# A change to a kernel

A Trainium2 kernel in Tile for eight cores. Each change is traced through the code before it is run; then its result is given, and at the end why.

## The inputs

From the reference program:

~~~python
kernel_name = 'mk_adj_ffn_d1_adj_r2_e09bed'
~~~

The reference program's inputs, by name, type and shape, before any split over the cores:

~~~text
x: bfloat16 [128, 128, 256]
adj: bfloat16 [128, 128]
L0_gnn_Wq: bfloat16 [256, 256]
L0_gnn_bq: bfloat16 [256]
L0_gnn_Wk: bfloat16 [256, 256]
L0_gnn_bk: bfloat16 [256]
L0_gnn_Wv: bfloat16 [256, 256]
L0_gnn_bv: bfloat16 [256]
L0_gnn_Wo: bfloat16 [256, 256]
L0_gnn_bo: bfloat16 [256]
L0_ffn_Wg: bfloat16 [256, 8]
L0_ffn_bg: bfloat16 [8]
L0_ffn_W1: bfloat16 [8, 256, 384]
L0_ffn_b1: bfloat16 [8, 384]
L0_ffn_W2: bfloat16 [8, 384, 256]
L0_ffn_b2: bfloat16 [8, 256]
~~~

## The kernel

This version passes the check below.

~~~python
import numpy as np
import concourse.bass as bass
from concourse import mybir
BF = mybir.dt.bfloat16
HF = mybir.dt.float16
F32 = mybir.dt.float32
I32 = mybir.dt.int32
U32 = mybir.dt.uint32
ALU = mybir.AluOpType
AF = mybir.ActivationFunctionType
AX = mybir.AxisListType
NB, D, NE, HID = 16, 256, 8, 384
SCALE = float(1.0 / np.sqrt(32.0))
DEN_SCALE = 2.0 ** -14
NSEG = 2
TPS = NB // NSEG
CAP = TPS * 128
BS = 256
NBLK = (2 * CAP - NE) // BS + NE
CAPS = CAP + BS
ROWS = NE * CAPS + BS
def input_shard_spec():
    return {"x": (("core_a", "core_b", "hbm"), None, None)}
def kernel(tc, ins, outs):
    import contextlib
    nc = tc.nc
    out = outs[0]
    g = lambda n: ins["L0_" + n]
    with contextlib.ExitStack() as st:
        st.enter_context(nc.allow_low_precision(reason="integer-valued indices and counts"))
        cst = st.enter_context(tc.sbuf_pool(name="cst", bufs=1))
        wk = st.enter_context(tc.sbuf_pool(name="wk", bufs=2))
        fk = st.enter_context(tc.sbuf_pool(name="fk", bufs=3))
        ast = st.enter_context(contextlib.ExitStack())
        pa = ast.enter_context(tc.psum_pool(name="pa", bufs=1))
        psc = pa.tile([128, 4, 2, 2, 128], F32, name="psc")
        pq = [pa.tile([128, 512], F32, name=f"pq{i}") for i in range(2)]
        pxp = pa.tile([128, 2, D], F32, name="pxp")
        ptp = pa.tile([128, 2, 512], HF, name="ptp")
        prr = pq[1][:, 256:512]
        x_sb = cst.tile([128, NB, D], BF, name="x_sb")
        wq = cst.tile([128, 2, D], BF, name="wq")
        wkk = cst.tile([128, 2, D], BF, name="wkk")
        wv = cst.tile([128, 2, D], BF, name="wv")
        wo = cst.tile([128, 2, D], BF, name="wo")
        wg = cst.tile([128, 2, NE], BF, name="wg")
        w1 = cst.tile([128, NE * 2 * HID], BF, name="w1")
        w2 = cst.tile([128, NE * 3 * D], BF, name="w2")
        adj = cst.tile([128, 128], BF, name="adj")
        brow = cst.tile([8, 128], BF, name="brow")
        b1r = cst.tile([NE, HID], BF, name="b1r")
        bo_row = cst.tile([1, D], BF, name="bo_row")
        bg_row = cst.tile([128, NE], BF, name="bg_row")
        xr = ins["x"].rearrange("b t d -> t b d")
        nc.sync.dma_start(out=x_sb[:, 0:2, :], in_=xr[:, 0:2, :])
        nc.scalar.dma_start(out=wq[:], in_=g("gnn_Wq").rearrange("(c p) n -> p c n", p=128))
        nc.sync.dma_start(out=x_sb[:, 2:4, :], in_=xr[:, 2:4, :])
        nc.scalar.dma_start(out=wkk[:], in_=g("gnn_Wk").rearrange("(c p) n -> p c n", p=128))
        nc.sync.dma_start(out=brow[0:2, :], in_=g("gnn_bq").rearrange("(c p) -> c p", p=128))
        nc.sync.dma_start(out=brow[2:4, :], in_=g("gnn_bk").rearrange("(c p) -> c p", p=128))
        nc.sync.dma_start(out=brow[4:6, :], in_=g("gnn_bv").rearrange("(c p) -> c p", p=128))
        nc.scalar.dma_start(out=adj[:], in_=ins["adj"][:, :])
        nc.scalar.dma_start(out=wv[:], in_=g("gnn_Wv").rearrange("(c p) n -> p c n", p=128))
        nc.scalar.dma_start(out=wo[:], in_=g("gnn_Wo").rearrange("(c p) n -> p c n", p=128))
        nc.sync.dma_start(out=bo_row[:], in_=g("gnn_bo").rearrange("(o n) -> o n", o=1))
        nc.sync.dma_start(out=wg[:], in_=g("ffn_Wg").rearrange("(c p) n -> p c n", p=128))
        nc.gpsimd.dma_start(out=bg_row[:], in_=g("ffn_bg").rearrange("(o n) -> o n", o=1).to_broadcast([128, NE]))
        nc.sync.dma_start(out=x_sb[:, 4:8, :], in_=xr[:, 4:8, :])
        nc.sync.dma_start(out=b1r[:], in_=g("ffn_b1")[:, :])
        for k in range(2, 4):
            nc.sync.dma_start(out=x_sb[:, 4 * k:4 * k + 4, :], in_=xr[:, 4 * k:4 * k + 4, :])
        b2all = cst.tile([128, NE * D], BF, name="b2all")
        zt = cst.tile([128, 2 * D], HF, name="zt")
        nc.vector.memset(zt[:].bitcast(F32), 0.0)
        zin = zt[:].rearrange("p (a d) -> p a d", a=2)
        xg = [nc.dram_tensor(f"xg{s}", (ROWS, D), HF) for s in range(NSEG)]
        yg = [nc.dram_tensor(f"yg{s}", (NBLK * BS, D), HF) for s in range(NSEG)]
        def late_loads(dep):
            nc.gpsimd.tensor_copy(w1[:, 0:1], dep)
            nc.gpsimd.tensor_copy(w2[:, 0:1], dep)
            nc.gpsimd.tensor_copy(b2all[:, 0:1], dep)
            for s in range(NSEG):
                nc.sync.dma_start(out=xg[s][NE * CAPS:ROWS, :].rearrange("(p a) d -> p a d", a=2), in_=zin)
            nc.sync.dma_start(out=w1[:].rearrange("p (e c n) -> p e c n", e=NE, c=2), in_=g("ffn_W1").rearrange("e (c p) n -> p e c n", p=128))
            nc.sync.dma_start(out=w2[:].rearrange("p (e c n) -> p e c n", e=NE, c=3), in_=g("ffn_W2").rearrange("e (c p) n -> p e c n", p=128))
            nc.sync.dma_start(out=b2all[:], in_=g("ffn_b2").rearrange("(o e) n -> o (e n)", o=1).to_broadcast([128, NE * D]))
        idh = cst.tile([128, 128], HF, name="idh")
        idb = cst.tile([128, 128], BF, name="idb")
        nc.gpsimd.memset(idb[:], 1.0)
        nc.gpsimd.affine_select(out=idb[:], in_=idb[:], pattern=[[-1, 128]], compare_op=ALU.is_equal,
                                fill=0.0, base=0, channel_multiplier=1)
        nc.vector.tensor_copy(idh[:], idb[:])
        mhalf = cst.tile([128, 4], F32, name="mhalf")
        nc.gpsimd.memset(mhalf[:], -0.5)
        row1 = cst.tile([128, 128], HF, name="row1")
        nc.gpsimd.memset(row1[:], 0.0)
        nc.gpsimd.memset(row1[0:1, :], 1.0)
        bo_f = cst.tile([128, D], HF, name="bo_f")
        nc.gpsimd.memset(bo_f[:], 0.0)
        mb = cst.tile([128, 128], BF, name="mb")
        big = 1e9 / SCALE
        nc.vector.tensor_scalar(out=mb[:], in0=adj[:], scalar1=big, scalar2=-big, op0=ALU.mult, op1=ALU.add)
        ones_h = cst.tile([128, 128], HF, name="ones_h")
        nc.gpsimd.memset(ones_h[:], 1.0)
        tri = cst.tile([128, 128], HF, name="tri")
        nc.gpsimd.affine_select(out=tri[:], in_=ones_h[:], pattern=[[1, 128]], compare_op=ALU.is_gt,
                                fill=0.0, base=0, channel_multiplier=-1)
        iota_e = cst.tile([128, NE], F32, name="iota_e")
        iota_i = cst.tile([128, 64], I32, name="iota_i")
        nc.gpsimd.iota(iota_i[:, 0:NE], pattern=[[1, NE]], base=0, channel_multiplier=0)
        nc.vector.tensor_copy(iota_e[:], iota_i[:, 0:NE])
        iota_b = cst.tile([128, NBLK], F32, name="iota_b")
        nc.gpsimd.iota(iota_i[:, 8:8 + NBLK], pattern=[[1, NBLK]], base=0, channel_multiplier=0)
        nc.vector.tensor_copy(iota_b[:], iota_i[:, 8:8 + NBLK])
        iota_p = cst.tile([128, 1], F32, name="iota_p")
        nc.gpsimd.iota(iota_i[:, 40:41], pattern=[[1, 1]], base=0, channel_multiplier=1)
        nc.vector.tensor_copy(iota_p[:], iota_i[:, 40:41])
        ebase = cst.tile([128, NE], F32, name="ebase")
        nc.vector.tensor_scalar(out=ebase[:], in0=iota_e[:], scalar1=float(CAPS), scalar2=None, op0=ALU.mult)
        b256 = cst.tile([128, NBLK], F32, name="b256")
        nc.vector.tensor_scalar(out=b256[:], in0=iota_b[:], scalar1=float(BS), scalar2=None, op0=ALU.mult)
        i256 = cst.tile([128, CAP // BS], F32, name="i256")
        nc.vector.tensor_scalar(out=i256[:], in0=iota_b[:, 0:CAP // BS], scalar1=float(BS), scalar2=None, op0=ALU.mult)
        le8 = cst.tile([128, NE, NE], F32, name="le8")
        nc.vector.tensor_tensor(out=le8[:], in0=iota_e[:].unsqueeze(1).to_broadcast([128, NE, NE]),
                                in1=iota_e[:].unsqueeze(2).to_broadcast([128, NE, NE]), op=ALU.is_le)
        bT = cst.tile([128, 8], F32, name="bT")
        tb = ptp[:, 0, :].bitcast(BF)
        nc.tensor.transpose(tb[:, 0:6], brow[0:6, :], idb[0:6, 0:6])
        nc.vector.tensor_copy(bT[:, 0:6], tb[:, 0:6])
        bvT = cst.tile([128, 2], BF, name="bvT")
        nc.vector.tensor_copy(bvT[:], tb[:, 4:6])
        pb = pq[0]
        for c in range(2):
            nc.tensor.matmul(pb[0:1, 0:D], bvT[:, c:c + 1], wo[:, c, :], start=(c == 0), stop=(c == 1))
        nc.vector.tensor_tensor(out=bo_f[0:1, :], in0=pb[0:1, 0:D], in1=bo_row[:], op=ALU.add)
        x1 = cst.tile([128, NB, D], F32, name="x1")
        oh = cst.tile([128, NB, 2, NE], HF, name="oh")
        posi = cst.tile([128, NB, 2], I32, name="posi")
        gidx = cst.tile([128, NB, 2], I32, name="gidx")
        gt = cst.tile([128, NB, 2], F32, name="gt")
        mxs = cst.tile([128, NB, 8], F32, name="mxs")
        xn = cst.tile([128, NB, D], HF, name="xn")
        v = cst.tile([128, 8, 8, 33], HF, name="v")
        nc.gpsimd.memset(v[:, :, :, 32:33], DEN_SCALE)
        def rstd(mv, n, nm):
            rs = wk.tile([128, n], F32, name="rs" + nm)
            ve = wk.tile([128, n], F32, name="ve" + nm)
            nc.vector.tensor_scalar(out=ve[:], in0=mv[:, :, 1], scalar1=1e-5, scalar2=None, op0=ALU.add)
            nc.gpsimd.tensor_tensor(out=rs[:], in0=ve[:], in1=mhalf[:, 0:n], op=ALU.pow)
            return rs
        def ln1(q):
            stt = wk.tile([128, 4, 6], F32, name="stta")
            mv = wk.tile([128, 4, 2], F32, name="mva")
            for j in range(4):
                nc.vector.bn_stats(out=stt[:, j, :], in_=x_sb[:, 4 * q + j, :])
                nc.vector.bn_aggr(out=mv[:, j, :], in_=stt[:, j, :])
            rs = rstd(mv, 4, "a")
            for j in range(4):
                nc.vector.tensor_scalar(out=xn[:, 4 * q + j, :], in0=x_sb[:, 4 * q + j, :], scalar1=mv[:, j, 0:1],
                                        scalar2=rs[:, j:j + 1], op0=ALU.subtract, op1=ALU.mult)
        tpc = [0]
        def tpslot():
            tpc[0] ^= 1
            return ptp[:, tpc[0], :]
        qkv = {}
        pqc = [0]
        def qkv_group(q):
            xnT = wk.tile([128, 2, 512], HF, name="xnT")
            qT = wk.tile([128, 2, 512], HF, name="qT")
            kT = wk.tile([128, 2, 512], HF, name="kT")
            qkv[q] = (qT, kT)
            def tr():
                for c in range(2):
                    tp = tpslot()
                    for j in range(4):
                        nc.tensor.transpose(tp[:, 128 * j:128 * j + 128], xn[:, 4 * q + j, 128 * c:128 * c + 128], idh[:])
                    nc.vector.tensor_copy(xnT[:, c, :], tp)
            def proj_qk(w, dst, b0):
                for c in range(2):
                    for k in range(2):
                        nc.tensor.matmul(pq[0][:], w[:, k, 128 * c:128 * c + 128], xnT[:, k, :], start=(k == 0), stop=(k == 1))
                    nc.scalar.activation(dst[:, c, :], pq[0][:], AF.Identity, bias=bT[:, b0 + c:b0 + c + 1])
            def proj_v():
                for j in range(4):
                    po = pq[1][:, 0:256]
                    for k in range(2):
                        nc.tensor.matmul(po, xnT[:, k, 128 * j:128 * j + 128], wv[:, k, :],
                                         start=(k == 0), stop=(k == 1), skip_group_check=True)
                    nc.scalar.copy(v[:, 4 * (q % 2) + j, :, 0:32], po.rearrange("p (h d) -> p h d", h=8))
            return [tr, lambda: proj_qk(wq, qT, 0), lambda: proj_qk(wkk, kT, 2), proj_v]
        Es = {}
        def scores(n):
            qT, kT = qkv[n // 4]
            t0, hb = 128 * (n % 4), n % 2
            for r in range(4):
                nc.tensor.matmul(psc[:, r, hb], mb[:], idb[:].unsqueeze(1).to_broadcast([128, 2, 128]),
                                 start=True, stop=False, skip_group_check=True)
            for c in range(2):
                for r in range(4):
                    nc.tensor.matmul(psc[:, r, hb, c, :], kT[32 * r:32 * r + 32, c, t0:t0 + 128],
                                     qT[32 * r:32 * r + 32, c, t0:t0 + 128], start=False,
                                     stop=(c == 1), skip_group_check=True)
            E_ = wk.tile([128, 4, 2, 128], BF, name="E_", bufs=3)
            nc.scalar.activation(E_[:], psc[:, :, hb], AF.Exp, scale=SCALE)
            Es[n] = E_
        ans = {}
        def attnv(n):
            E_ = Es.pop(n)
            hb = n % 2
            nm = psc[:, :, hb].rearrange("p r c n -> p r (c n)")[:, :, 0:66].rearrange("p r (c d) -> p r c d", c=2)
            for c in range(2):
                for r in range(4):
                    nc.tensor.matmul(nm[:, r, c, :], E_[:, r, c, :], v[:, n % 8, 4 * c + r, :], start=True, stop=True, skip_group_check=True)
            rec = wk.tile([128, 4, 2], F32, name="rec")
            nc.vector.reciprocal(rec[:], nm[:, :, :, 32])
            an = wk.tile([128, 2, 4, 32], HF, name="an", bufs=3)
            nc.vector.tensor_scalar(out=rec[:], in0=rec[:], scalar1=DEN_SCALE, scalar2=None, op0=ALU.mult)
            nc.vector.tensor_tensor(out=an[:].rearrange("p c r d -> p r c d"), in0=nm[:, :, :, 0:32],
                                    in1=rec[:].unsqueeze(3).to_broadcast([128, 4, 2, 32]), op=ALU.mult)
            ans[n] = an
        xn2s = {}
        def proj(n):
            an = ans.pop(n)
            tp = tpslot()[:, 0:256].rearrange("p (c n) -> p c n", c=2)
            for c in range(2):
                nc.tensor.transpose(tp[:, c, :], an[:, c].rearrange("p h d -> p (h d)"), idh[:])
            aT = wk.tile([128, 2, 128], HF, name="aT")
            nc.vector.tensor_copy(aT[:], tp)
            xp = pxp[:, n % 2, :]
            nc.tensor.matmul(xp, idb[:], x_sb[:, n, :], start=True, stop=False, skip_group_check=True)
            nc.tensor.matmul(xp, row1[:], bo_f[:], start=False, stop=False, skip_group_check=True)
            for c in range(2):
                nc.tensor.matmul(xp, aT[:, c, :], wo[:, c, :], start=False, stop=(c == 1), skip_group_check=True)
            nc.scalar.copy(x1[:, n, :], xp)
            if n % 2 == 0:
                xn2s["mv"] = wk.tile([128, 2, 2], F32, name="mvb")
            mv = xn2s["mv"]
            stt = wk.tile([128, 6], F32, name="sttb")
            nc.vector.bn_stats(out=stt[:], in_=xp)
            nc.vector.bn_aggr(out=mv[:, n % 2, :], in_=stt[:])
            if n % 2 == 1:
                rs = rstd(mv, 2, "b")
                xn2 = wk.tile([128, 2, D], HF, name="xn2", bufs=4)
                for j in range(2):
                    nc.vector.tensor_scalar(out=xn2[:, j, :], in0=x1[:, n - 1 + j, :], scalar1=mv[:, j, 0:1],
                                            scalar2=rs[:, j:j + 1], op0=ALU.subtract, op1=ALU.mult)
                xn2s[n // 2] = xn2
        acc_prev = [None]
        def route(u):
            t = 2 * u
            seg = t // TPS
            xn2 = xn2s.pop(u)
            tp = tpslot().rearrange("p (c j n) -> p c j n", c=2, j=2)
            for c in range(2):
                for j in range(2):
                    nc.tensor.transpose(tp[:, c, j, :], xn2[:, j, 128 * c:128 * c + 128], idh[:])
            xn2T = wk.tile([128, 2, 256], HF, name="xn2T")
            nc.vector.tensor_copy(xn2T[:], tp.rearrange("p c j n -> p c (j n)"))
            rp = prr[:, 0:16].rearrange("p (j e) -> p j e", j=2)
            for j in range(2):
                for c in range(2):
                    nc.tensor.matmul(rp[:, j, :], xn2T[:, c, 128 * j:128 * j + 128], wg[:, c, :],
                                     start=(c == 0), stop=(c == 1), skip_group_check=True)
            s = wk.tile([128, 2, NE], F32, name="s")
            nc.vector.tensor_tensor(out=s[:], in0=rp, in1=bg_row[:].unsqueeze(1).to_broadcast([128, 2, NE]), op=ALU.add)
            ix = wk.tile([128, 2, 8], U32, name="ix")
            for j in range(2):
                nc.vector.max(out=mxs[:, t + j, :], in_=s[:, j, :])
                nc.vector.max_index(out=ix[:, j, :], in_max=mxs[:, t + j, :], in_values=s[:, j, :])
            ixf = wk.tile([128, 2, 2], F32, name="ixf")
            nc.vector.tensor_copy(ixf[:], ix[:, :, 0:2])
            nc.vector.tensor_tensor(out=oh[:, t:t + 2], in0=iota_e[:].unsqueeze(1).unsqueeze(1).to_broadcast([128, 2, 2, NE]),
                                    in1=ixf[:].unsqueeze(3).to_broadcast([128, 2, 2, NE]), op=ALU.is_equal)
            A = wk.tile([128, 2, NE], HF, name="A")
            nc.vector.tensor_tensor(out=A[:], in0=oh[:, t:t + 2, 0, :], in1=oh[:, t:t + 2, 1, :], op=ALU.add)
            rk = prr[:, 16:32].rearrange("p (j e) -> p j e", j=2)
            first = t % TPS == 0
            for j in range(2):
                nc.tensor.matmul(rk[:, j, :], tri[:], A[:, j, :], start=True, stop=(first and j == 0), skip_group_check=True)
                if not first:
                    nc.tensor.matmul(rk[:, j, :], ones_h[:], acc_prev[0][:], start=False, stop=(j == 0), skip_group_check=True)
                if j == 1:
                    nc.tensor.matmul(rk[:, j, :], ones_h[:], A[:, 0, :], start=False, stop=True, skip_group_check=True)
            acc = wk.tile([128, NE], HF, name="acc", bufs=3)
            nc.gpsimd.tensor_tensor(out=acc[:], in0=A[:, 0, :], in1=A[:, 1, :], op=ALU.add)
            if not first:
                nc.gpsimd.tensor_tensor(out=acc[:], in0=acc[:], in1=acc_prev[0][:], op=ALU.add)
            acc_prev[0] = acc
            rkb = wk.tile([128, 2, NE], F32, name="rkb")
            nc.vector.tensor_tensor(out=rkb[:], in0=rk, in1=ebase[:].unsqueeze(1).to_broadcast([128, 2, NE]), op=ALU.add)
            tmp = wk.tile([128, 2, 2, NE], F32, name="tmp")
            nc.vector.tensor_tensor(out=tmp[:], in0=oh[:, t:t + 2], in1=rkb[:].unsqueeze(2).to_broadcast([128, 2, 2, NE]), op=ALU.mult)
            nc.vector.tensor_reduce(out=posi[:, t:t + 2, :], in_=tmp[:], axis=AX.X, op=ALU.add)
            for j in range(2):
                for k in range(2):
                    inst = nc.gpsimd.indirect_dma_start(
                        out=xg[seg][:, :], out_offset=bass.IndirectOffsetOnAxis(ap=posi[:, t + j, k:k + 1], axis=0),
                        in_=xn2[:, j, :], in_offset=None)
                    tc.declare_no_dep(inst.ins, group=f"sc{seg}", reason="scatters write distinct rows")
                    tc.add_to_no_dep_group(f"sc{seg}", inst.ins)
        def gates(seg):
            a, b = seg * TPS, (seg + 1) * TPS
            d12 = wk.tile([128, TPS], F32, name="d12")
            nc.vector.tensor_tensor(out=d12[:], in0=mxs[:, a:b, 1], in1=mxs[:, a:b, 0], op=ALU.subtract)
            ge = wk.tile([128, TPS], F32, name="ge")
            nc.scalar.activation(ge[:], d12[:], AF.Exp)
            gp = wk.tile([128, TPS], F32, name="gp")
            nc.vector.tensor_scalar(out=gp[:], in0=ge[:], scalar1=1.0, scalar2=None, op0=ALU.add)
            nc.vector.reciprocal(gt[:, a:b, 0], gp[:])
            nc.vector.tensor_tensor(out=gt[:, a:b, 1], in0=gt[:, a:b, 0], in1=ge[:], op=ALU.mult)
        def table(seg):
            cp = prr[:, 32:40]
            nc.tensor.matmul(cp, ones_h[:], acc_prev[0][:], start=True, stop=True, skip_group_check=True)
            pofs = wk.tile([1, NE], I32, name="pofs")
            nc.vector.tensor_tensor(out=pofs[:], in0=cp[0:1], in1=ebase[0:1], op=ALU.add)
            _, pads = nc.values_load_multi_w_load_instructions(pofs[0:1, :], engines=[mybir.EngineType.SP], min_val=0, max_val=NE * CAPS)
            for e in range(NE):
                inst = nc.sync.dma_start(out=xg[seg][bass.ds(pads[e], BS), :].rearrange("(p a) d -> p a d", a=2), in_=zin)
                tc.declare_no_dep(inst.ins, group=f"sc{seg}", reason="pad rows lie past the scattered rows")
                tc.add_to_no_dep_group(f"sc{seg}", inst.ins)
            n256 = CAP // BS
            gtm = wk.tile([128, NE, n256], F32, name="gtm")
            nc.vector.tensor_tensor(out=gtm[:], in0=cp.unsqueeze(2).to_broadcast([128, NE, n256]),
                                    in1=i256[:].unsqueeze(1).to_broadcast([128, NE, n256]), op=ALU.is_gt)
            nbk = wk.tile([128, NE], F32, name="nbk")
            nc.vector.tensor_reduce(out=nbk[:], in_=gtm[:], axis=AX.X, op=ALU.add)
            lm = wk.tile([128, NE, NE], F32, name="lm")
            nc.vector.tensor_tensor(out=lm[:], in0=le8[:], in1=nbk[:].unsqueeze(1).to_broadcast([128, NE, NE]), op=ALU.mult)
            ends = wk.tile([128, NE], F32, name="ends")
            nc.vector.tensor_reduce(out=ends[:], in_=lm[:], axis=AX.X, op=ALU.add)
            geb = wk.tile([128, NBLK, NE], F32, name="geb")
            nc.vector.tensor_tensor(out=geb[:], in0=iota_b[:].unsqueeze(2).to_broadcast([128, NBLK, NE]),
                                    in1=ends[:].unsqueeze(1).to_broadcast([128, NBLK, NE]), op=ALU.is_ge)
            ebk = wk.tile([128, NBLK], F32, name="ebk")
            nc.vector.tensor_reduce(out=ebk[:], in_=geb[:], axis=AX.X, op=ALU.add)
            voff = wk.tile([128, NE], F32, name="voff")
            nc.vector.tensor_scalar(out=voff[:], in0=nbk[:], scalar1=-float(BS), scalar2=float(CAPS), op0=ALU.mult, op1=ALU.add)
            nc.vector.tensor_tensor(out=geb[:], in0=geb[:], in1=voff[:].unsqueeze(1).to_broadcast([128, NBLK, NE]), op=ALU.mult)
            off = wk.tile([128, NBLK], F32, name="off")
            nc.vector.tensor_reduce(out=off[:], in_=geb[:], axis=AX.X, op=ALU.add)
            nc.vector.tensor_tensor(out=off[:], in0=off[:], in1=b256[:], op=ALU.add)
            tbl = wk.tile([1, 3, NBLK], I32, name="tbl")
            nc.vector.tensor_scalar(out=tbl[:, 0, :], in0=off[0:1, :], scalar1=float(NE * CAPS), scalar2=None, op0=ALU.min)
            nc.vector.tensor_scalar(out=tbl[:, 1, :], in0=ebk[0:1, :], scalar1=float(NE - 1), scalar2=768.0, op0=ALU.min, op1=ALU.mult)
            nc.vector.tensor_scalar(out=tbl[:, 2, :], in0=ebk[0:1, :], scalar1=float(NE - 1), scalar2=float(D), op0=ALU.min, op1=ALU.mult)
            ohb = wk.tile([NE, NBLK], BF, name="ohb")
            nc.vector.tensor_scalar(out=ohb[:], in0=ebk[0:NE, :], scalar1=iota_p[0:NE, :], scalar2=None, op0=ALU.is_equal)
            bps = prr[:, 48:48 + 3 * NBLK].rearrange("p (c b) -> p c b", c=3)
            for c in range(3):
                nc.tensor.matmul(bps[:, c, :], b1r[:, 128 * c:128 * c + 128], ohb[:], start=True, stop=True, skip_group_check=True)
            bias = wk.tile([128, 3, NBLK], F32, name="bias")
            nc.vector.tensor_copy(bias[:], bps)
            dl = wk.tile([128, NE], F32, name="dl")
            nc.vector.tensor_tensor(out=dl[:], in0=ends[:], in1=nbk[:], op=ALU.subtract)
            nc.vector.scalar_tensor_tensor(out=dl[:], in0=dl[:], scalar=float(BS), in1=ebase[:], op0=ALU.mult, op1=ALU.subtract)
            a, b = seg * TPS, (seg + 1) * TPS
            dm = wk.tile([128, TPS, 2, NE], F32, name="dm")
            nc.vector.tensor_tensor(out=dm[:], in0=oh[:, a:b], in1=dl[:].unsqueeze(1).unsqueeze(1).to_broadcast([128, TPS, 2, NE]), op=ALU.mult)
            dr = wk.tile([128, TPS, 2], F32, name="dr")
            nc.vector.tensor_reduce(out=dr[:], in_=dm[:], axis=AX.X, op=ALU.add)
            nc.vector.tensor_tensor(out=gidx[:, a:b, :], in0=dr[:], in1=posi[:, a:b, :], op=ALU.add)
            _, offs = nc.values_load_multi_w_load_instructions(tbl[0:1, 0, :], engines=[mybir.EngineType.SP], min_val=0, max_val=NE * CAPS)
            _, wofs = nc.values_load_multi_w_load_instructions(tbl[0:1, 1, :], engines=[mybir.EngineType.PE], min_val=0, max_val=(NE - 1) * 768)
            _, eids = nc.values_load_multi_w_load_instructions(tbl[0:1, 2, :], engines=[mybir.EngineType.DVE], min_val=0, max_val=(NE - 1) * D)
            return offs, wofs, eids, bias
        def block(seg, b, offs, wofs, eids, bias):
            xb = fk.tile([128, 2, D], HF, name="xb", bufs=5)
            nc.sync.dma_start(out=xb[:], in_=xg[seg][bass.ds(offs[b], BS), :].rearrange("(j p) d -> p j d", p=128))
            tp = pf.tile([128, 2, 2, 128], HF, name="tpb")
            for c in range(2):
                for j in range(2):
                    nc.tensor.transpose(tp[:, c, j, :], xb[:, j, 128 * c:128 * c + 128], idh[:])
            xT = fk.tile([128, 2, 256], HF, name="xT")
            nc.vector.tensor_copy(xT[:], tp[:].rearrange("p c j n -> p c (j n)"))
            hT = fk.tile([128, 3, 256], HF, name="hT")
            ps = pf.tile([128, 4, 256], F32, name="ps1")
            for c in range(3):
                for k in range(2):
                    nc.tensor.matmul(ps[:, c, :], w1[:, bass.ds(wofs[b] + (k * HID + 128 * c), 128)], xT[:, k, :],
                                     start=(k == 0), stop=(k == 1))
                nc.scalar.activation(hT[:, c, :], ps[:, c, :], AF.Gelu, bias=bias[:, c, b:b + 1])
            yp = pf.tile([128, 2, D], F32, name="yp")
            for j in range(2):
                for c in range(3):
                    nc.tensor.matmul(yp[:, j, :], hT[:, c, 128 * j:128 * j + 128], w2[:, bass.ds(wofs[b] + c * D, D)],
                                     start=(c == 0), stop=(c == 2))
            yb = fk.tile([128, 2, D], HF, name="yb")
            nc.vector.tensor_tensor(out=yb[:], in0=yp[:], in1=b2all[:, bass.ds(eids[b], D)].unsqueeze(1).to_broadcast([128, 2, D]), op=ALU.add)
            nc.sync.dma_start(out=yg[seg][BS * b:BS * b + BS, :].rearrange("(j p) d -> p j d", p=128), in_=yb[:])
        def combine(q):
            seg = 4 * q // TPS
            ob = fk.tile([128, 4, D], BF, name="ob", bufs=4)
            for j in range(4):
                t = 4 * q + j
                ys = []
                for k in range(2):
                    y = fk.tile([128, D], HF, name=f"y{k}")
                    nc.gpsimd.indirect_dma_start(out=y[:], out_offset=None, in_=yg[seg][:, :],
                                                 in_offset=bass.IndirectOffsetOnAxis(ap=gidx[:, t, k:k + 1], axis=0))
                    ys.append(y)
                nc.vector.scalar_tensor_tensor(out=x1[:, t, :], in0=ys[0][:], scalar=gt[:, t, 0:1], in1=x1[:, t, :],
                                               op0=ALU.mult, op1=ALU.add)
                nc.vector.scalar_tensor_tensor(out=ob[:, j, :], in0=ys[1][:], scalar=gt[:, t, 1:2], in1=x1[:, t, :],
                                               op0=ALU.mult, op1=ALU.add)
            dst = cst.tile([128, 8, 4, D], BF, name=f"ev{q}")
            with tc.collective(replica_groups=[list(range(8))], shared_outs=[dst[:]], sems=1) as cc:
                (recv,) = cc.sems
                cc.remote_dma_broadcast_einops(dst[:], ob[:], remote_sem=recv, repeat="R p j f -> S p R j f")
                cc.wait_inc(recv, 16, acquire=[dst[:]])
            for r in range(8):
                eng = nc.sync if r % 2 == 0 else nc.scalar
                eng.dma_start(out=out[16 * r + 4 * q:16 * r + 4 * q + 4].rearrange("b t d -> t b d"), in_=dst[:, r])
        ln1(0)
        late = []
        for f in qkv_group(0):
            f()
        late_loads(qkv[0][0][:, 0, 0:1])
        for q in range(1, 4):
            ln1(q)
        scores(0)
        tabs = []
        pend = []
        for n in range(NB):
            if n % 4 == 0 and n < 12:
                pend = qkv_group(n // 4 + 1)
            if n >= 1:
                proj(n - 1)
            attnv(n)
            if n < NB - 1:
                if (n + 1) % 4 == 0:
                    while pend:
                        pend.pop(0)()
                scores(n + 1)
            if n % 2 == 0 and n >= 2:
                route(n // 2 - 1)
                if n % TPS == 0:
                    gates(n // TPS - 1)
                    tabs.append(table(n // TPS - 1))
            if pend:
                pend.pop(0)()
        proj(NB - 1)
        route(NB // 2 - 1)
        gates(NSEG - 1)
        tabs.append(table(NSEG - 1))
        ast.close()
        pf = st.enter_context(tc.psum_pool(name="pf", bufs=2, reuse_waits="tile"))
        for b in range(NBLK):
            block(0, b, *tabs[0])
        for q in range(2):
            combine(q)
        for b in range(NBLK):
            block(1, b, *tabs[1])
        for q in range(2, 4):
            combine(q)
~~~

## The check

Each version is built for the chip and then run in the instruction-level simulator with its race detector on. The run must end, and the outputs must be finite and agree with the reference within bounds. A version can fail by a data race, a semaphore race, a deadlock, NaN or inf, wrong values, a read of memory that it has not written, or a refusal by the build. The simulator fills memory that was never written with NaN and refuses most reads of bytes that still belong to an earlier tile. Tile gives a tile its slot at its first write; tiles of one tag take their slots in the order in which the code first writes them, while other ready work may be reordered; a deadlock over slots is found when the kernel is built.

## Change 1, to the kernel above

~~~diff
--- before.py
+++ after.py
@@ -36,7 +36,9 @@
         psc = pa.tile([128, 4, 2, 2, 128], F32, name="psc")
         pq = [pa.tile([128, 512], F32, name=f"pq{i}") for i in range(2)]
         pxp = pa.tile([128, 2, D], F32, name="pxp")
-        ptp = pa.tile([128, 2, 512], HF, name="ptp")
+        ptt = pa.tile([128, 2, 512], HF, name="ptt")
+        ptp = ptt[:, 0, :]
+        pta = ptt[:, 1, :].rearrange("p (a n) -> p a n", a=2)
         prr = pq[1][:, 256:512]
         x_sb = cst.tile([128, NB, D], BF, name="x_sb")
         wq = cst.tile([128, 2, D], BF, name="wq")
@@ -125,7 +127,7 @@
         nc.vector.tensor_tensor(out=le8[:], in0=iota_e[:].unsqueeze(1).to_broadcast([128, NE, NE]),
                                 in1=iota_e[:].unsqueeze(2).to_broadcast([128, NE, NE]), op=ALU.is_le)
         bT = cst.tile([128, 8], F32, name="bT")
-        tb = ptp[:, 0, :].bitcast(BF)
+        tb = ptp.bitcast(BF)
         nc.tensor.transpose(tb[:, 0:6], brow[0:6, :], idb[0:6, 0:6])
         nc.vector.tensor_copy(bT[:, 0:6], tb[:, 0:6])
         bvT = cst.tile([128, 2], BF, name="bvT")
@@ -149,46 +151,43 @@
             nc.vector.tensor_scalar(out=ve[:], in0=mv[:, :, 1], scalar1=1e-5, scalar2=None, op0=ALU.add)
             nc.gpsimd.tensor_tensor(out=rs[:], in0=ve[:], in1=mhalf[:, 0:n], op=ALU.pow)
             return rs
-        def ln1(q):
-            stt = wk.tile([128, 4, 6], F32, name="stta")
-            mv = wk.tile([128, 4, 2], F32, name="mva")
+        mv1, rs1 = {}, {}
+        def ln1_stats(n):
+            q, j = n // 4, n % 4
+            if j == 0:
+                mv1[q] = wk.tile([128, 4, 2], F32, name="mva", bufs=3)
+            stt = wk.tile([128, 6], F32, name="stta")
+            nc.vector.bn_stats(out=stt[:], in_=x_sb[:, n, :])
+            nc.vector.bn_aggr(out=mv1[q][:, j, :], in_=stt[:])
+            if j == 3:
+                rs1[q] = rstd(mv1[q], 4, "a")
+        def ln1_apply(q):
             for j in range(4):
-                nc.vector.bn_stats(out=stt[:, j, :], in_=x_sb[:, 4 * q + j, :])
-                nc.vector.bn_aggr(out=mv[:, j, :], in_=stt[:, j, :])
-            rs = rstd(mv, 4, "a")
-            for j in range(4):
-                nc.vector.tensor_scalar(out=xn[:, 4 * q + j, :], in0=x_sb[:, 4 * q + j, :], scalar1=mv[:, j, 0:1],
-                                        scalar2=rs[:, j:j + 1], op0=ALU.subtract, op1=ALU.mult)
-        tpc = [0]
-        def tpslot():
-            tpc[0] ^= 1
-            return ptp[:, tpc[0], :]
+                nc.vector.tensor_scalar(out=xn[:, 4 * q + j, :], in0=x_sb[:, 4 * q + j, :], scalar1=mv1[q][:, j, 0:1],
+                                        scalar2=rs1[q][:, j:j + 1], op0=ALU.subtract, op1=ALU.mult)
         qkv = {}
-        pqc = [0]
         def qkv_group(q):
             xnT = wk.tile([128, 2, 512], HF, name="xnT")
             qT = wk.tile([128, 2, 512], HF, name="qT")
             kT = wk.tile([128, 2, 512], HF, name="kT")
             qkv[q] = (qT, kT)
-            def tr():
-                for c in range(2):
-                    tp = tpslot()
-                    for j in range(4):
-                        nc.tensor.transpose(tp[:, 128 * j:128 * j + 128], xn[:, 4 * q + j, 128 * c:128 * c + 128], idh[:])
-                    nc.vector.tensor_copy(xnT[:, c, :], tp)
-            def proj_qk(w, dst, b0):
-                for c in range(2):
+            def tr(c):
+                for j in range(4):
+                    nc.tensor.transpose(ptp[:, 128 * j:128 * j + 128], xn[:, 4 * q + j, 128 * c:128 * c + 128], idh[:])
+                nc.vector.tensor_copy(xnT[:, c, :], ptp)
+            def proj_qk(w, dst, b0, c):
+                for k in range(2):
+                    nc.tensor.matmul(pq[0][:], w[:, k, 128 * c:128 * c + 128], xnT[:, k, :], start=(k == 0), stop=(k == 1))
+                nc.scalar.activation(dst[:, c, :], pq[0][:], AF.Identity, bias=bT[:, b0 + c:b0 + c + 1])
+            def proj_v(jj):
+                for j in range(2):
                     for k in range(2):
-                        nc.tensor.matmul(pq[0][:], w[:, k, 128 * c:128 * c + 128], xnT[:, k, :], start=(k == 0), stop=(k == 1))
-                    nc.scalar.activation(dst[:, c, :], pq[0][:], AF.Identity, bias=bT[:, b0 + c:b0 + c + 1])
-            def proj_v():
-                for j in range(4):
-                    po = pq[1][:, 0:256]
-                    for k in range(2):
-                        nc.tensor.matmul(po, xnT[:, k, 128 * j:128 * j + 128], wv[:, k, :],
-                                         start=(k == 0), stop=(k == 1), skip_group_check=True)
-                    nc.scalar.copy(v[:, 4 * (q % 2) + j, :, 0:32], po.rearrange("p (h d) -> p h d", h=8))
-            return [tr, lambda: proj_qk(wq, qT, 0), lambda: proj_qk(wkk, kT, 2), proj_v]
+                        nc.tensor.matmul(pq[0][:, D * j:D * j + D], xnT[:, k, 128 * (2 * jj + j):128 * (2 * jj + j) + 128], wv[:, k, :],
+                                         start=(k == 0), stop=(k == 1))
+                vs = 4 * (q % 2) + 2 * jj
+                nc.scalar.copy(v[:, vs:vs + 2, :, 0:32], pq[0][:].rearrange("p (j h d) -> p j h d", j=2, h=8))
+            return [lambda: tr(0), lambda: tr(1), lambda: proj_qk(wq, qT, 0, 0), lambda: proj_qk(wq, qT, 0, 1),
+                    lambda: proj_qk(wkk, kT, 2, 0), lambda: proj_qk(wkk, kT, 2, 1), lambda: proj_v(0), lambda: proj_v(1)]
         Es = {}
         def scores(n):
             qT, kT = qkv[n // 4]
@@ -219,54 +218,68 @@
             nc.vector.tensor_tensor(out=an[:].rearrange("p c r d -> p r c d"), in0=nm[:, :, :, 0:32],
                                     in1=rec[:].unsqueeze(3).to_broadcast([128, 4, 2, 32]), op=ALU.mult)
             ans[n] = an
-        xn2s = {}
-        def proj(n):
+        mv2s, xn2s, rss, aTs = {}, {}, {}, {}
+        def proj_t(n):
             an = ans.pop(n)
-            tp = tpslot()[:, 0:256].rearrange("p (c n) -> p c n", c=2)
+            tp = pta[:, n % 2, :].rearrange("p (c n) -> p c n", c=2)
             for c in range(2):
                 nc.tensor.transpose(tp[:, c, :], an[:, c].rearrange("p h d -> p (h d)"), idh[:])
             aT = wk.tile([128, 2, 128], HF, name="aT")
             nc.vector.tensor_copy(aT[:], tp)
+            aTs[n] = aT
             xp = pxp[:, n % 2, :]
             nc.tensor.matmul(xp, idb[:], x_sb[:, n, :], start=True, stop=False, skip_group_check=True)
             nc.tensor.matmul(xp, row1[:], bo_f[:], start=False, stop=False, skip_group_check=True)
+        def proj_o(n):
+            aT = aTs.pop(n)
+            xp = pxp[:, n % 2, :]
             for c in range(2):
                 nc.tensor.matmul(xp, aT[:, c, :], wo[:, c, :], start=False, stop=(c == 1), skip_group_check=True)
             nc.scalar.copy(x1[:, n, :], xp)
+        def ln2_stats(n):
+            xp = pxp[:, n % 2, :]
             if n % 2 == 0:
-                xn2s["mv"] = wk.tile([128, 2, 2], F32, name="mvb")
-            mv = xn2s["mv"]
+                mv2s[n // 2] = wk.tile([128, 2, 2], F32, name="mvb")
+            mv = mv2s[n // 2]
             stt = wk.tile([128, 6], F32, name="sttb")
             nc.vector.bn_stats(out=stt[:], in_=xp)
             nc.vector.bn_aggr(out=mv[:, n % 2, :], in_=stt[:])
             if n % 2 == 1:
-                rs = rstd(mv, 2, "b")
-                xn2 = wk.tile([128, 2, D], HF, name="xn2", bufs=4)
-                for j in range(2):
-                    nc.vector.tensor_scalar(out=xn2[:, j, :], in0=x1[:, n - 1 + j, :], scalar1=mv[:, j, 0:1],
-                                            scalar2=rs[:, j:j + 1], op0=ALU.subtract, op1=ALU.mult)
-                xn2s[n // 2] = xn2
-        acc_prev = [None]
-        def route(u):
-            t = 2 * u
-            seg = t // TPS
-            xn2 = xn2s.pop(u)
-            tp = tpslot().rearrange("p (c j n) -> p c j n", c=2, j=2)
+                rss[n // 2] = rstd(mv, 2, "b")
+        def ln2_apply(u):
+            mv, rs = mv2s.pop(u), rss.pop(u)
+            xn2 = wk.tile([128, 2, D], HF, name="xn2", bufs=4)
+            for j in range(2):
+                nc.vector.tensor_scalar(out=xn2[:, j, :], in0=x1[:, 2 * u + j, :], scalar1=mv[:, j, 0:1],
+                                        scalar2=rs[:, j:j + 1], op0=ALU.subtract, op1=ALU.mult)
+            xn2s[u] = xn2
+        def route_t(u):
+            xn2 = xn2s[u]
+            tp = ptp.rearrange("p (c j n) -> p c j n", c=2, j=2)
             for c in range(2):
                 for j in range(2):
                     nc.tensor.transpose(tp[:, c, j, :], xn2[:, j, 128 * c:128 * c + 128], idh[:])
             xn2T = wk.tile([128, 2, 256], HF, name="xn2T")
             nc.vector.tensor_copy(xn2T[:], tp.rearrange("p c j n -> p c (j n)"))
+            xn2s[u, "T"] = xn2T
+        def route_r(u):
+            xn2T = xn2s.pop((u, "T"))
             rp = prr[:, 0:16].rearrange("p (j e) -> p j e", j=2)
             for j in range(2):
                 for c in range(2):
                     nc.tensor.matmul(rp[:, j, :], xn2T[:, c, 128 * j:128 * j + 128], wg[:, c, :],
                                      start=(c == 0), stop=(c == 1), skip_group_check=True)
+        acc_prev = [None]
+        As = {}
+        def route_top(u):
+            t = 2 * u
+            rp = prr[:, 0:16].rearrange("p (j e) -> p j e", j=2)
             s = wk.tile([128, 2, NE], F32, name="s")
             nc.vector.tensor_tensor(out=s[:], in0=rp, in1=bg_row[:].unsqueeze(1).to_broadcast([128, 2, NE]), op=ALU.add)
             ix = wk.tile([128, 2, 8], U32, name="ix")
             for j in range(2):
                 nc.vector.max(out=mxs[:, t + j, :], in_=s[:, j, :])
+            for j in range(2):
                 nc.vector.max_index(out=ix[:, j, :], in_max=mxs[:, t + j, :], in_values=s[:, j, :])
             ixf = wk.tile([128, 2, 2], F32, name="ixf")
             nc.vector.tensor_copy(ixf[:], ix[:, :, 0:2])
@@ -274,6 +287,10 @@
                                     in1=ixf[:].unsqueeze(3).to_broadcast([128, 2, 2, NE]), op=ALU.is_equal)
             A = wk.tile([128, 2, NE], HF, name="A")
             nc.vector.tensor_tensor(out=A[:], in0=oh[:, t:t + 2, 0, :], in1=oh[:, t:t + 2, 1, :], op=ALU.add)
+            As[u] = A
+        def route_rank(u):
+            t = 2 * u
+            A = As.pop(u)
             rk = prr[:, 16:32].rearrange("p (j e) -> p j e", j=2)
             first = t % TPS == 0
             for j in range(2):
@@ -287,18 +304,23 @@
             if not first:
                 nc.gpsimd.tensor_tensor(out=acc[:], in0=acc[:], in1=acc_prev[0][:], op=ALU.add)
             acc_prev[0] = acc
+        def route_pos(u):
+            t = 2 * u
+            rk = prr[:, 16:32].rearrange("p (j e) -> p j e", j=2)
             rkb = wk.tile([128, 2, NE], F32, name="rkb")
             nc.vector.tensor_tensor(out=rkb[:], in0=rk, in1=ebase[:].unsqueeze(1).to_broadcast([128, 2, NE]), op=ALU.add)
             tmp = wk.tile([128, 2, 2, NE], F32, name="tmp")
             nc.vector.tensor_tensor(out=tmp[:], in0=oh[:, t:t + 2], in1=rkb[:].unsqueeze(2).to_broadcast([128, 2, 2, NE]), op=ALU.mult)
             nc.vector.tensor_reduce(out=posi[:, t:t + 2, :], in_=tmp[:], axis=AX.X, op=ALU.add)
-            for j in range(2):
-                for k in range(2):
-                    inst = nc.gpsimd.indirect_dma_start(
-                        out=xg[seg][:, :], out_offset=bass.IndirectOffsetOnAxis(ap=posi[:, t + j, k:k + 1], axis=0),
-                        in_=xn2[:, j, :], in_offset=None)
-                    tc.declare_no_dep(inst.ins, group=f"sc{seg}", reason="scatters write distinct rows")
-                    tc.add_to_no_dep_group(f"sc{seg}", inst.ins)
+        def scatter(u, j):
+            t = 2 * u
+            seg = t // TPS
+            for k in range(2):
+                inst = nc.gpsimd.indirect_dma_start(
+                    out=xg[seg][:, :], out_offset=bass.IndirectOffsetOnAxis(ap=posi[:, t + j, k:k + 1], axis=0),
+                    in_=xn2s[u][:, j, :], in_offset=None)
+                tc.declare_no_dep(inst.ins, group=f"sc{seg}", reason="scatters write distinct rows")
+                tc.add_to_no_dep_group(f"sc{seg}", inst.ins)
         def gates(seg):
             a, b = seg * TPS, (seg + 1) * TPS
             d12 = wk.tile([128, TPS], F32, name="d12")
@@ -361,6 +383,8 @@
             nc.vector.tensor_reduce(out=dr[:], in_=dm[:], axis=AX.X, op=ALU.add)
             nc.vector.tensor_tensor(out=gidx[:, a:b, :], in0=dr[:], in1=posi[:, a:b, :], op=ALU.add)
             _, offs = nc.values_load_multi_w_load_instructions(tbl[0:1, 0, :], engines=[mybir.EngineType.SP], min_val=0, max_val=NE * CAPS)
+            return offs, tbl, bias
+        def table_regs(offs, tbl, bias):
             _, wofs = nc.values_load_multi_w_load_instructions(tbl[0:1, 1, :], engines=[mybir.EngineType.PE], min_val=0, max_val=(NE - 1) * 768)
             _, eids = nc.values_load_multi_w_load_instructions(tbl[0:1, 2, :], engines=[mybir.EngineType.DVE], min_val=0, max_val=(NE - 1) * D)
             return offs, wofs, eids, bias
@@ -411,41 +435,70 @@
             for r in range(8):
                 eng = nc.sync if r % 2 == 0 else nc.scalar
                 eng.dma_start(out=out[16 * r + 4 * q:16 * r + 4 * q + 4].rearrange("b t d -> t b d"), in_=dst[:, r])
-        ln1(0)
-        late = []
-        for f in qkv_group(0):
+        for n in range(4):
+            ln1_stats(n)
+        ln1_apply(0)
+        ms = st.enter_context(contextlib.ExitStack())
+        ms.enter_context(tc.manual_schedule(engines={mybir.EngineType.PE, mybir.EngineType.Activation, mybir.EngineType.DVE, mybir.EngineType.Pool}))
+        for i, f in enumerate(qkv_group(0)):
             f()
-        late_loads(qkv[0][0][:, 0, 0:1])
-        for q in range(1, 4):
-            ln1(q)
+            if i == 1:
+                late_loads(qkv[0][0][:, 0, 0:1])
+            if 2 <= i < 6:
+                ln1_stats(i + 2)
         scores(0)
+        ln1_apply(1)
         tabs = []
         pend = []
-        for n in range(NB):
-            if n % 4 == 0 and n < 12:
+        LAST = NB + 5
+        for n in range(LAST):
+            if n % 4 == 0 and n // 4 + 1 < 4:
+                if n // 4 + 1 >= 2:
+                    ln1_apply(n // 4 + 1)
                 pend = qkv_group(n // 4 + 1)
-            if n >= 1:
-                proj(n - 1)
-            attnv(n)
-            if n < NB - 1:
-                if (n + 1) % 4 == 0:
-                    while pend:
-                        pend.pop(0)()
-                scores(n + 1)
-            if n % 2 == 0 and n >= 2:
-                route(n // 2 - 1)
-                if n % TPS == 0:
-                    gates(n // TPS - 1)
-                    tabs.append(table(n // TPS - 1))
+            odd = n % 2 == 1
+            if n < NB:
+                attnv(n)
+            m = n - 1
+            if m < NB and m >= 0:
+                proj_t(m)
+            u = (n - 3) // 2
+            if odd and 0 <= u < NB // 2:
+                ln2_apply(u)
             if pend:
                 pend.pop(0)()
-        proj(NB - 1)
-        route(NB // 2 - 1)
-        gates(NSEG - 1)
-        tabs.append(table(NSEG - 1))
+            if m < NB and m >= 0:
+                proj_o(m)
+            if odd and 0 <= u < NB // 2:
+                route_t(u)
+            u2 = (n - 4) // 2
+            if not odd and 0 <= u2 < NB // 2:
+                route_top(u2)
+            if m < NB and m >= 0:
+                ln2_stats(m)
+            if n + 1 < NB:
+                scores(n + 1)
+            if n + 8 < NB:
+                ln1_stats(n + 8)
+            if pend:
+                pend.pop(0)()
+            if odd and 0 <= u < NB // 2:
+                route_r(u)
+            if not odd and 0 <= u2 < NB // 2:
+                route_rank(u2)
+                route_pos(u2)
+                scatter(u2, 0)
+                scatter(u2, 1)
+                if (2 * u2 + 2) % TPS == 0:
+                    gates(u2 // (TPS // 2))
+                    tabs.append(table(u2 // (TPS // 2)))
+        ms.close()
         ast.close()
         pf = st.enter_context(tc.psum_pool(name="pf", bufs=2, reuse_waits="tile"))
+        tabs[0] = table_regs(*tabs[0])
         for b in range(NBLK):
+            if b == 6:
+                tabs[1] = table_regs(*tabs[1])
             block(0, b, *tabs[0])
         for q in range(2):
             combine(q)
~~~

### Trace

**Step 1. The hunks in order.**
- PSUM: `ptp` (two halves of one bank) becomes `ptt`. `ptp` is now its first half as an AP, and `pta` is the second half split in two 256-column slots.
- `tb` bitcasts the new `ptp`.
- `ln1` splits into `ln1_stats(n)` and `ln1_apply(q)`. Tag `mva` gets 3 buffers, `stta` shrinks to [128, 6], and `rsa`/`vea` keep 2.
- `qkv_group` returns eight closures instead of four. V projections move from `pq[1]` to `pq[0]`, two tiles per bank.
- `proj` becomes `proj_t`, `proj_o`, `ln2_stats` and `ln2_apply`.
- `route` becomes `route_t`, `route_r`, `route_top`, `route_rank`, `route_pos` and `scatter`.
- `table` loses the PE and DVE register loads to `table_regs`.
- The driver runs PE, Activation, DVE and Pool under `tc.manual_schedule`, calls `late_loads` inside the group-0 loop, and runs 21 staggered trips.

**Step 2. PSUM slots.** `ptt` is 2 × 512 × 2 bytes = 2048 bytes, one bank, the same as before. `ptp.rearrange("p (c j n) -> p c j n", c=2, j=2)` gives n=128, which is right. `pta[:, n % 2, :]` holds 256 columns, which fits two 128-column transposes. Could a transpose disturb a neighbour slot? The Trainium skill's PSUM page says a 2-byte transpose clears the bank's written bits and overwrites only its words. Nothing accumulates in `ptt`, so no data is lost.

**Step 3. ln1.** Stats 0 to 3 run first, then `ln1_apply(0)`. Stats 4 to 7 run for i = 2..5 through `ln1_stats(i + 2)`. `ln1_apply(1)` follows `scores(0)`, so `rs1[1]` exists. Trips n=0..7 give stats 8 to 15. `ln1_apply(2)` at n=4 needs 8..11, made at n=0..3; `ln1_apply(3)` at n=8 needs 12..15, made at n=4..7. `rs1[2]`, written at n=3, takes the slot of `rs1[0]`, last read before the loop. The fourth `mva`, at n=4, takes the slot of `mv1[0]`, also finished. There is no slot cycle here.

**Step 4. late_loads.** The loop is `for i, f in enumerate(qkv_group(0)): f()`, then `if i == 1: late_loads(qkv[0][0][:, 0, 0:1])`. The closures are tr(0), tr(1), proj_qk(wq, qT, 0, 0), and so on. `qkv[0][0]` is `qT`. Who has written `qT[:, 0, 0:1]` by the end of i=1?
- i=0: four transposes into `ptp`, then `xnT[:, 0, :]`.
- i=1: the same for `xnT[:, 1, :]`.
- i=2: `nc.scalar.activation(dst[:, c, :], ...)` with dst = `qT`, c=0. This is the first write of `qT`.

So `nc.gpsimd.tensor_copy(w1[:, 0:1], dep)` is traced one closure before the first write of `dep`. In the version before, `late_loads` came after all closures of the group, so `qT` was full.

Could the dependency tracker turn this into a read after the write? Dependencies are taken from the order in which instructions are traced. No earlier writer of this tile exists, so the copy has no producer, and the later activation becomes a write after this read. Could an earlier tile of tag `qT` lend valid bytes? Group 0 is the first use of the tag, so there is none. The tile also takes its slot at its first write, so this read precedes even the slot. The read concerns all 128 partitions, one fp16 column, and happens three times (w1, w2, b2all).

The copied values are later covered by the three weight DMAs, so they would not reach an output. The read itself is still of bytes never written, which the check refuses.

**Step 5. The group closures in the loop.** Two closures go per trip. At n=3 the first pop is index 6, proj_v(0); `scores(4)` follows. qT and kT of group 1 finished at index 5, at n=2. proj_v(1) is the second pop at n=3, and `attnv(4)` comes at n=4. For group 2, V slots 0..3 are rewritten at n=7, after `attnv(3)` at n=3. qT of group 2 is written at n=5 in group 0's slot, last read by `scores(3)` at n=2. In proj_v, j=0 finishes its group before j=1's start clears the bits of the bank, so its sums stand.

**Step 6. pxp across the split.** `proj_t(m)` opens the group at `pxp[:, m % 2]` and `proj_o(m)` closes it in the same trip. Between them PE touches only `pq[0]` or `ptp`. The other half is complete, and a start clears bits and not data. `ln2_stats(m)` reads it before the next writer of that half, two trips later. This holds.

**Step 7. Routing stages.** For u=0: stats at n=1 and n=2, `ln2_apply(0)` at n=3, `route_t` and `route_r` at n=3, then top, rank, pos and scatter at n=4. For u=3 the last stage is n=10, with `gates(0)` and `table(0)`. For u=7 the last stage is n=18, within range(21), with `gates(1)`. mvb of u+2 is allocated at n=2u+5, after its last reader at 2u+3. `xn2` has four buffers and lives about one trip. `route_rank` of u uses `acc_prev` of u−1, and `first` falls at u=0 and u=4. Nothing disagrees.

**Step 8. table_regs.** `tbl` and `bias` have two buffers and one tile per segment. `tabs[1]` becomes a four-tuple at b=6 of segment 0, before its blocks. The Activation and DVE work after `ms.close()` finds `tbl` still live. No early read arises.

**Step 9. Weighing.** Only step 4 leaves a fault, and it does not depend on schedule: the Pool copy has no earlier writer of `qT` in any order that tracing allows. The expected first failure is an unwritten read at that copy. Less likely forms of the same fault are a stall over a tile that has no slot yet, a refusal by the build, or NaN reported on the way.

Verdict before the run: it reads memory that it has not written, or goes out of bounds (chance of passing: 5 in 100).

### Result

The version read memory that it had not written, or went out of bounds.

~~~text
concourse.bass_interp.WorkerFailure: Worker process crashed during simulation: 1 (exit code 1), 2 (exit code 1), 3 (exit code 1), 4 (exit code 1), 5 (exit code 1), 6 (exit code 1), 7 (exit code 1), 8 (exit code 1)
Worker 1 raised RuntimeError: Attempt to read data for sbuf tensor qT_221 (id: 55) accessed memory that's uninitialized
(The other workers' errors are in this exception's `raised`, and on stderr.)
~~~

## Trying a fix

Step 4 found this fault: `qT_221` is the group-0 `qT`, read as `dep` by the Pool copies when `i == 1`. Its first write is the closure at index 2. The repair calls `late_loads` after that closure, which writes exactly `qT[:, 0, :]`.

~~~diff
--- before.py
+++ after.py
@@ -443,5 +443,5 @@
         for i, f in enumerate(qkv_group(0)):
             f()
-            if i == 1:
+            if i == 2:
                 late_loads(qkv[0][0][:, 0, 0:1])
             if 2 <= i < 6:
~~~

At `i == 2` the activation of `proj_qk(wq, qT, 0, 0)` has been traced, so the three copies wait for it and read written bytes. The activation needs nothing from `late_loads`, so the fixed Pool order gains no cycle, and no tile is added. The remaining risk is a second fault hidden behind this early stop, in the staggered trips or in `table_regs`; steps 5 to 8 found none. Chance of passing: 84 in 100.

The patched version passed the check.

The run confirms that the one moved index removes the unwritten read and that no second fault was hidden behind it; the patched version was not run on a chip. The patch cures the fault, since the copies now have a written source to wait for. It keeps the call inside the split group and gives up one closure of its early placement.

## Why change 1 failed

The rule that a read of unwritten bytes is refused comes from the check's description and the message; that the read came first comes from the code. Before the change, `late_loads` followed every closure of group 0, so its source was full.

On a chip the output would likely be unharmed (not run): the copies move arbitrary values into columns that the three weight DMAs overwrite, and nothing reads them between. What is lost is the intended delay of the loads.

The trace in hindsight. Step 4 decided it by running the closures by index; its three copies, one fp16 column and 128 partitions hold. Step 8 is false in "The Activation and DVE work after `ms.close()` finds `tbl` still live": `tbl` is loaded there by PE and DVE, while Activation reads `bias`. Recounted, 2048 bytes for `ptt`, stats 8 to 15 in trips 0 to 7, and the last route stage at n=18 of 21 trips hold. Step 4's statement about the order that Tile derives rested on inference about the builder. The message settles the doubt in step 9 between an unwritten read and a stall, refusal or NaN, and the pass of the patched version agrees with steps 5 to 7, which found no further fault.

To carry over. When a call that reads a tile is moved, even one that reads it merely as a timing dependency, check that a write of exactly those bytes comes before it in the code, even where the copied value is later overwritten; in a loop over closures, count the closures to that write.
